# A change to a kernel

A Trainium2 kernel in raw Bass. Each change is traced through the code before it is run; then its result is given, and at the end why.

## The inputs

From the reference program:

~~~python
kernel_name = 'mk_macaron_d1_jaxref_r8_7b21a2'
_drawn_inputs = setup_inputs
def setup_inputs(seed: int=0):
    np.random.seed(seed)
    _w = jnp.asarray
    def _L0_attn_setup():
        import jax, jax.numpy as jnp
        import numpy as np
        HIDDEN = 256
        N_HEADS = 16
        N_KV_HEADS = 4
        HEAD_DIM = 128
        THETA = 10000.0
        MASK_NEG = -2.3819763e+38
        def apply_rotary_emb(x, theta=THETA):
            B, S, H, D = x.shape
            half = D // 2
            freqs = 1.0 / theta ** (jnp.arange(0, D, 2, dtype=jnp.float32) / D)
            ang = jnp.arange(S, dtype=jnp.float32)[:, None] * freqs[None, :]
            cos = jnp.cos(ang)[None, :, None, :]
            sin = jnp.sin(ang)[None, :, None, :]
            xf = x.astype(jnp.float32)
            x1, x2 = (xf[..., :half], xf[..., half:])
            real = x1 * cos - x2 * sin
            imag = x1 * sin + x2 * cos
            return jnp.concatenate([real, imag], axis=-1).astype(x.dtype)
        key = jax.random.key(seed)
        k1, k2, k3 = jax.random.split(key, 3)
        B, S = (2, 256)
        lim_qkv = 1.0 / np.sqrt(HIDDEN)
        lim_o = 1.0 / np.sqrt(N_HEADS * HEAD_DIM)
        x = jax.random.normal(k1, (B, S, HIDDEN), dtype=jnp.float32)
        Wqkv = jax.random.uniform(k2, (HIDDEN, (N_HEADS + 2 * N_KV_HEADS) * HEAD_DIM), minval=-lim_qkv, maxval=lim_qkv, dtype=jnp.float32)
        Wo = jax.random.uniform(k3, (N_HEADS * HEAD_DIM, HIDDEN), minval=-lim_o, maxval=lim_o, dtype=jnp.float32)
        return {'x': x, 'Wqkv': Wqkv, 'Wo': Wo}
    _L0_attn_in = _L0_attn_setup()
    def _L0_ffn_setup():
        import jax, jax.numpy as jnp
        import numpy as np
        B, T, D, F, E, K = (2, 128, 256, 96, 16, 2)
        key = jax.random.key(seed)
        k0, k1, k2, k3, k4 = jax.random.split(key, 5)
        scale = 0.02
        return {'x': jax.random.normal(k0, (B, T, D), dtype=jnp.float32), 'router_w': jax.random.normal(k1, (D, E), dtype=jnp.float32) * scale, 'gate_w': jax.random.normal(k2, (E, D, F), dtype=jnp.float32) * scale, 'up_w': jax.random.normal(k3, (E, D, F), dtype=jnp.float32) * scale, 'down_w': jax.random.normal(k4, (E, F, D), dtype=jnp.float32) * scale}
    _L0_ffn_in = _L0_ffn_setup()
    _d = {'L0_attn_x': _L0_attn_in['x'], 'L0_attn_Wqkv': _L0_attn_in['Wqkv'], 'L0_attn_Wo': _L0_attn_in['Wo'], 'L0_ffn_router_w': _L0_ffn_in['router_w'], 'L0_ffn_gate_w': _L0_ffn_in['gate_w'], 'L0_ffn_up_w': _L0_ffn_in['up_w'], 'L0_ffn_down_w': _L0_ffn_in['down_w']}
    _x0 = _d['L0_attn_x']
    _d['L0_attn_x'] = jax.random.normal(jax.random.fold_in(jax.random.key(seed), 1), (4, 512, 256), dtype=_x0.dtype)
    del _x0
    return _d
def setup_inputs(seed=0):
    import zlib
    import numpy as np
    out = dict(_drawn_inputs(seed))
    spreads = {}
    factors = {'L0_ffn_router_w': 8.0,
     'L0_ffn_gate_w': 7.789,
     'L0_ffn_up_w': 7.719,
     'L0_ffn_down_w': 7.69}
    for name, (base, spread) in spreads.items():
        noise = np.random.default_rng([zlib.crc32(name.encode()), seed]).standard_normal(out[name].shape)
        drawn = base * np.exp(spread * noise) if base else spread * noise
        out[name] = jnp.asarray(drawn.astype(out[name].dtype))
    for name, factor in factors.items():
        out[name] = (out[name] * factor).astype(out[name].dtype)
    return out
~~~

## The kernel

This version passes the check below. Parts that the changes do not touch are left out, as marked.

~~~python
from contextlib import ExitStack
import concourse.bass as bass
import numpy as np
from concourse import mybir
F32 = mybir.dt.float32
F32R = mybir.dt.float32r
BF16 = mybir.dt.bfloat16
I32 = mybir.dt.int32
ALU = mybir.AluOpType
ACT = mybir.ActivationFunctionType
AX_X = mybir.AxisListType.X
P = 128
EPS = 1e-5
class Sizes:
    def __init__(self, x, wqkv, wo, router, gate):
        self.B, self.S, self.D = x
        self.E, _, self.F = gate
        self.EF = self.E * self.F
        self.NC = self.EF // P
        self.T = self.S // P
        self.K = self.D // P
        self.H = wo[0] // P
        self.KV = (wqkv[1] // P - self.H) // 2
        self.G = self.H // self.KV
        self.UG = self.NC
# ... lines 26 to 29 left out
        self.NQ = self.E // self.QE
        self.UF = self.UG + self.UD
# ... lines 32 to 41 stand in the diff
    def sem(name):
        return ctx.enter_context(nc.semaphore(name))
    wF = sb("wF", [P, 2 * z.UF, 512], F32R)
    wA = sb("wA", [P, 2 * z.UA, 512], F32R)
    x = sb("x", [P, B, T, D], F32)
    xf = sb("xf", [P, K, S], F32)
    xh = sb("xh", [P, K, S], F32R)
    xl = sb("xl", [P, K, S], F32R)
    work = sb("work", [P, T * D], F32)
    ident = sb("ident", [P, P], F32)
# ... lines 52 to 58 left out
    with ExitStack() as own:
        stage = sb("stage", [P, 4, 512], F32, own)
# ... lines 61 to 79 stand in the diff
    w_hi = sem("w_hi")
    w_lo_d = sem("w_lo_d")
    w_lo_p = sem("w_lo_p")
# ... lines 83 to 85 left out
    up_done = sem("up_done")
    cb_done = sem("cb_done")
    down_done = sem("down_done")
    silu_done = sem("silu_done")
    sc_done = sem("sc_done")
    h_done = sem("h_done")
    hi_done = sem("hi_done")
    lo_done = sem("lo_done")
    stat_step = sem("stat_step")
    xn_done = sem("xn_done")
    xnT_done = sem("xnT_done")
    xf_done = sem("xf_done")
    xh_done = sem("xh_done")
    xl_done = sem("xl_done")
    logit_done = sem("logit_done")
# ... lines 101 to 104 left out
    combT_done = sem("combT_done")
    ffn_evac = sem("ffn_evac")
    ffn_back = sem("ffn_back")
# ... lines 108 to 119 stand in the diff
    SBANK, TBANK, OBANK, WBANK, JBANK = 0, 3, 5, 6, 7
    def tiles_before(k):
        g, i = divmod(k, T)
        return g * T * (T + 1) // 2 + i * (i + 1) // 2
# ... lines 124 to 127 left out
        return next(d for d in range(1, 9) if bank_of((m - d) % M) == bank_of(m % M))
    KCOL, VCOL = G, G + 1
    LAST_GROUP = UB - T
    LN_GROUP = KV - 2
# ... lines 132 to 167 left out
        first = carried.get((engine, g - 1), [])
# ... lines 169 to 171 left out
    order = [(k, n) for g in range(KV) for w, k, n in group_order("pe", g) if w == "J"]
    JN = len(order)
    def task_count(k, col):
        more, k = divmod(k, UB)
        n = order.index((k, col))
        before = order[:n]
# ... lines 178 to 190 stand in the diff
        return wF[:, set_base(g) + 2 * G + part]
    def v_at(g, part):
        return wF[:, set_base(g) + 2 * G + 2 + part]
    def pT_at(n, part):
# ... lines 195 to 200 stand in the diff
    def wo_w(g, h, part):
        hq = G * g + h
        at = (hq % 2) * D
# ... lines 204 to 206 left out
    AU = z.UA // B
    FIRST = [KCOL, *range(G), VCOL]
    def head_of(engine):
# ... lines 210 to 220 stand in the diff
    def down_w(wt, base, c, k, part):
        at = (c % 2) * D + k * P
# ... lines 223 to 229 stand in the diff
            if b == 1:
                sp.dma_start(ident[:], A["ident"]).then_inc(const_in, 16)
                sp.dma_start(router[:], A["router"]).then_inc(const_in, 16)
                sp.dma_start(revidx[:], A["revidx"]).then_inc(const_in, 16)
                sp.dma_start(identb[:], A["identb"]).then_inc(const_in, 16)
                sp.dma_start(expand[:], A["expand"]).then_inc(const_in, 16)
                sp.dma_start(causal[:], A["causal"]).then_inc(const_in, 16)
            sp.dma_start(x[:, b], A["x"][b]).then_inc(x_in, 16)
            if b == 0:
                for u in range(4):
                    sp.dma_start(stage[:, u], A["wffn"][u]).then_inc(raw_in[u], 16)
# ... lines 241 to 282 stand in the diff
                wA[:, bass.ds((b * AU + j) * 2, 1)].rearrange("p a c -> p (a c)")
            nc.scalar.activation(dst, stage[:, j % 2], ACT.Copy).then_inc(aw_hi, 1)
        def xf_copy(n):
            act.wait_ge(xnT_done, n + 1)
# ... lines 287 to 290 left out
        def x_hi(n):
            for k in range(K):
                nc.scalar.activation(xh[:, k], xf[:, k], ACT.Copy).then_inc(xh_done, 1)
        def logit_exp(n):
            act.wait_ge(lshift_done, n + 1)
            nc.scalar.activation(lg[:, 1], lg[:, 0], ACT.Exp).then_inc(lexp_done, 1)
        def combT_copy(n):
            act.wait_ge(combT_ps, n + 1)
            nc.scalar.activation(combT[:], ps[:, LOG].bitcast(BF16)[:, 0:S], ACT.Copy).then_inc(combT_done, 1)
# ... lines 300 to 311 left out
        def first(n):
            xf_copy(n)
            act.wait_ge(xf_done, n + 1)
            x_hi(n)
            logit_exp(n)
        def evacuate(n):
            act.wait_ge(down_done, (n + 1) * NC)
            nc.scalar.activation(work[:], ps[:, DOWN:DOWN + 2], ACT.Copy, scale=0.5).then_inc(ffn_evac, 1)
        def batch(turn, n, last):
            for c in range(2, NC):
                silu(n, c)
                if c == NC - 1 and not last:
# ... lines 324 to 336 stand in the diff
            silu(n + 1, 0)
            act.wait_ge(cb_done, (n + 1) * z.NQ)
            combT_copy(n + 1)
            h_hi(n + 1, 0)
# ... lines 341 to 350 stand in the diff
            with act.Fori(n0, n0 + B - 1) as n:
# ... lines 352 to 362 stand in the diff
        def task(b, k, col, counts=None):
            c = counts or [JB[i] * b + v for i, v in enumerate(task_count(k, col))]
# ... lines 365 to 367 left out
            act.wait_ge(proj_done, c[0] + 1)
            if col == VCOL:
                if k >= 0:
                    act.wait_ge(pv_done, b * PB + max(tiles_before(g * T - T), 1))
# ... lines 372 to 377 stand in the diff
            scale = 1.0 if col == KCOL else SCALE
            slot = rope_slot(k, col, counts)
            nc.scalar.activation(ropeB[0:HP, slot], ps[HP:P, JBANK], ACT.Copy, scale=scale)
            nc.scalar.activation(ropeB[HP:P, slot], ps[0:HP, JBANK], ACT.Copy, scale=scale).then_inc(proj_act, 1)
        def rope_hi(b, k, col, counts=None):
# ... lines 383 to 408 left out
        def do(b, items):
            for what, k, n in items:
# ... lines 411 to 416 left out
                elif what == "Ja":
                    task(b, k, n)
# ... lines 419 to 453 stand in the diff
            ins.then_inc(stat_step, 1)
            chain["n"] += 1
            dve.wait_ge(stat_step, chain["n"] + chain["loop"])
# ... lines 457 to 463 left out
        def norm_apply(b):
            for t in range(T):
                ins = nc.vector.tensor_scalar(work[:, t * D:(t + 1) * D], xb(b, t), mv[:, 0, t:t + 1], rs[:, 1, t:t + 1],
# ... lines 467 to 472 stand in the diff
                dve.wait_ge(xh_done, K * n + k + 1)
                nc.vector.tensor_tensor(xl[:, k], xf[:, k], xh[:, k].bitcast(F32), ALU.subtract).then_inc(xl_done, 1)
# ... lines 475 to 477 left out
        def route_shift(n):
            dve.wait_ge(logit_done, n + 1)
            L = ps[:, LOG, 0:T * E].rearrange("p (t e) -> p t e", t=T)
            link(nc.vector.tensor_reduce(lm[:, 0], L, AX_X, ALU.max))
            nc.vector.tensor_tensor(lg[:, 0], L, bc(lm[:, 0]), ALU.subtract).then_inc(lshift_done, 1)
# ... lines 483 to 488 left out
        def route_first(n):
            dve.wait_ge(lexp_done, n + 1)
            pick(lg[:, 1], lm[:, 0], lg[:, 2], lg[:, 3])
            link(nc.vector.scalar_tensor_tensor(lg[:, 0], lg[:, 3], -4.0, lg[:, 1], ALU.mult, ALU.add))
        def route_second(n):
            pick(lg[:, 0], lm[:, 1], lg[:, 2], lg[:, 4])
# ... lines 495 to 505 left out
        def norm_stats(b, t):
            nc.vector.bn_stats(stats[:, t], xb(b, t)).then_inc(stat_step, 1)
            chain["n"] += 1
# ... lines 509 to 525 left out
        def rsqrt_step():
            v, y, a, b2 = rs[:, 0], rs[:, 1], rs[:, 2], rs[:, 3]
            link(nc.vector.tensor_tensor(a, y, y, ALU.mult))
            link(nc.vector.scalar_tensor_tensor(b2, a, -0.5, v, ALU.mult, ALU.mult))
            link(nc.vector.scalar_tensor_tensor(y, b2, 1.5, y, ALU.add, ALU.mult))
        def normalise(b):
            for t in range(T):
                ins = nc.vector.tensor_scalar(work[:, t * D:(t + 1) * D], xb(b, t), mv[:, 0, t:t + 1], rs[:, 1, t:t + 1],
                                              ALU.subtract, ALU.mult)
            ins.then_inc(axn_done, 1)
        def ax_los(b):
            for kk in range(K):
                dve.wait_ge(ax_hi, K * b + kk + 1)
                nc.vector.tensor_tensor(xl[:, kk], xf[:, kk], xh[:, kk].bitcast(F32), ALU.subtract).then_inc(ax_lo, 1)
        def task(b, k, col, counts=None):
# ... lines 541 to 586 left out
        def do(b, items):
            for what, k, n in items:
# ... lines 589 to 596 left out
                elif what in ("x_add", "x_add2"):
                    x_add(b, k, 2 * n + (what == "x_add2"))
# ... lines 599 to 605 stand in the diff
                    elif n == T:
                        rsqrt_start()
                        rsqrt_step()
# ... lines 609 to 630 stand in the diff
            with dve.Fori(0, B - 1) as b:
                chain["loop"] = b * PER2
# ... lines 633 to 646 left out
        def first(n, b):
            norm(n, b)
            x_lo(n)
            route_shift(n)
            route_first(n)
            route_second(n)
            route_parts(n)
        def residual(n, b):
            dve.wait_ge(ffn_back, n + 1)
# ... lines 656 to 664 stand in the diff
                    for t in range(T):
                        norm_stats(b + 1, t)
# ... lines 667 to 681 left out
            if not last:
# ... lines 683 to 722 stand in the diff
            cc = n * NC + c
            pool.wait_ge(hi_done, cc + 1)
            if not (type(n) is int and cc < 2):
                pool.wait_ge(down_done, cc - 1)
            nc.gpsimd.tensor_tensor(hl[:, c % 2], stage[:, 2 + c % 2], hh[:, c % 2].bitcast(F32), ALU.subtract).then_inc(lo_done, 1)
# ... lines 728 to 735 stand in the diff
        def attn_w_lo(b, j):
            pool.wait_ge(aw_hi, b * AU + j + 1)
            at = (b * AU + j) * 2
            hi, lo = (wA[:, at + q] if type(b) is int else wA[:, bass.ds(at + q, 1)].rearrange("p a c -> p (a c)") for q in (0, 1))
            nc.gpsimd.tensor_tensor(lo, stage[:, j % 2], hi.bitcast(F32), ALU.subtract).then_inc(aw_lo, 1)
        def ffn(n0):
            h_lo(n0, 0)
            h_lo(n0, 1)
# ... lines 744 to 754 stand in the diff
            c = counts or [JB[i] * b + v for i, v in enumerate(task_count(k, col))]
            g = k // T + 1
            pool.wait_ge(proj_act, c[0] + 1)
# ... lines 758 to 762 left out
        def rope_lo(b, k, col, counts=None):
            c = counts or [JB[i] * b + v for i, v in enumerate(task_count(k, col))]
            g = k // T + 1
            pool.wait_ge(q_hi, c[2] + 1)
            hi, lo = (k_at(g, q) if col == KCOL else q_at(g, col, q) for q in (0, 1))
            nc.gpsimd.tensor_tensor(lo, xf[:, rope_slot(k, col, counts)], hi.bitcast(F32), ALU.subtract).then_inc(q_lo, 1)
        def do(b, items):
# ... lines 770 to 792 stand in the diff
            return nc.tensor.matmul(out, lhsT, rhs, start=start, stop=stop, **kw)
        def transposes(n):
            pe.wait_ge(xn_done, n + 1)
# ... lines 796 to 808 left out
        def comb_transposes(n):
            pe.wait_ge(comb_done, n + 1)
            for t in range(T):
                ins = nc.tensor.transpose(ps[:, LOG].bitcast(BF16)[:, t * P:(t + 1) * P], comb[:, t], identb[:])
            ins.then_inc(combT_ps, 1)
# ... lines 814 to 846 left out
        def back(n):
            pe.wait_ge(ffn_evac, n + 1)
            for t in range(T):
                for k in range(K):
                    at = (t % 2) * D + k * P
# ... lines 852 to 867 stand in the diff
            comb_transposes(n + 1)
# ... lines 869 to 871 left out
            combine(n + 1, 1)
# ... lines 873 to 882 stand in the diff
            down(wd, base, n0, 0)
            with pe.Fori(n0, n0 + B - 1) as n:
# ... lines 885 to 925 stand in the diff
                pe.wait_ge(q_lo, (G + 1) * (KV * b + g) + 2 + h)
# ... lines 927 to 941 left out
        def values_of(b, k, j):
            g, i = divmod(k, T)
            tb = tiles_before(k) + j
            pe.wait_ge(pt_lo, b * PB + tb + 1)
# ... lines 946 to 951 stand in the diff
            o = ps[:, OBANK]
            mm(o, v_at(g, 0)[:, keys], pT_at(tb, 0), j == 0, False)
            mm(o, v_at(g, 1)[:, keys], pT_at(tb, 0), False, False)
            mm(o, v_at(g, 0)[:, keys], pT_at(tb, 1), False, j == i).then_inc(pv_done, 1)
# ... lines 956 to 967 left out
        def do(b, items):
            for what, k, n in items:
# ... lines 970 to 973 left out
                elif what == "V":
# ... lines 975 to 1003 stand in the diff
        L0_attn_x, L0_attn_Wqkv, L0_attn_Wo, L0_ffn_router_w, L0_ffn_gate_w, L0_ffn_up_w, L0_ffn_down_w))
    z = Sizes(x.shape, wqkv.shape, wo.shape, rw.shape, gw.shape)
    B, S, D, T, K, H, KV, G = z.B, z.S, z.D, z.T, z.K, z.H, z.KV, z.G
# ... lines 1007 to 1019 left out
    expand = np.zeros((P, z.E * z.FC), f)
# ... lines 1021 to 1048 left out
~~~

## The check

Each version is built for the chip and then run in the instruction-level simulator with its race detector on. The run must end, and the outputs must be finite and agree with the reference within bounds. A version can fail by a data race, a semaphore race, a deadlock, NaN or inf, wrong values, a read of memory that it has not written, or a refusal by the build. The simulator fills memory that was never written with NaN and refuses most reads of bytes that still belong to an earlier tile.

## Change 1, to the kernel above

~~~diff
--- before.py
+++ after.py
@@ -32,10 +32,10 @@
         self.UQ = self.KV * 3
         self.UO = self.H // 2
         self.UA = self.UQ + self.UO
-def build(nc, A, z, attn=True, ffn2=True):
+def build(nc, A, z):
     with ExitStack() as ctx:
-        program(nc, A, z, ctx, attn, ffn2)
-def program(nc, A, z, ctx, attn, ffn2):
+        program(nc, A, z, ctx)
+def program(nc, A, z, ctx):
     B, S, D, E, T, K, NC, G, KV = z.B, z.S, z.D, z.E, z.T, z.K, z.NC, z.G, z.KV
     def sb(name, shape, dt, at=ctx):
         return at.enter_context(nc.sbuf_tensor("sb_" + name, shape, dt))
@@ -61,19 +61,21 @@
         hh = sb("hh", [P, 2, 512], F32R, own)
         hl = sb("hl", [P, 2, 512], F32R, own)
         expand = sb("expand", [P, z.NQ * P], BF16, own)
+        expand_end = sb("expand_end", [P, P, 2], F32, own)
         combT = sb("combT", [P, S], BF16, own)
         comb = sb("comb", [P, T, P], BF16, own)
         lg = sb("lg", [P, 5, T, E], F32, own)
         lm = sb("lm", [P, 4, T], F32, own)
-    if attn:
-        own = ctx.enter_context(ExitStack())
-        prob = [sb("prob0", [P, G, S - P], F32, own), sb("prob1", [P, G, S], F32, own)]
-        ropeB = sb("ropeB", [P, 2, S], F32, own)
-        nmax = sb("nmax", [P, 2, G], F32, own)
-        ssum = sb("ssum", [P, 2, G], F32, own)
-        rinv = sb("rinv", [P, 4, G], F32, own)
-        cos = sb("cos", [P, S], F32, own)
-        sin = sb("sin", [P, S], F32, own)
+    own = ctx.enter_context(ExitStack())
+    cos = sb("cos", [P, S], F32, own)
+    sin = sb("sin", [P, S], F32, own)
+    prob1 = sb("prob1", [P, G, S], F32, own)
+    prob0 = sb("prob0", [P, G, S - P], F32, own)
+    prob = [prob0, prob1]
+    ropeB = sb("ropeB", [P, 2, S], F32, own)
+    nmax = sb("nmax", [P, 2, G], F32, own)
+    ssum = sb("ssum", [P, 2, G], F32, own)
+    rinv = sb("rinv", [P, 4, G], F32, own)
     ps = ctx.enter_context(nc.psum_tensor("ps", [P, 8, 512], F32))
     GATE, UP, CB, DOWN, MISC, LOG = 0, 1, 2, 3, 5, 7
     raw_in = [sem(f"raw_in{i}") for i in range(4)]
@@ -108,12 +110,12 @@
     x_done = sem("x_done")
     out_done = sem("out_done")
     comb_zero = sem("comb_zero")
-    sems = """aw_lo aw_hi tab_in ax_hi ax_lo axn_done axT_done axf_done proj_done proj_act proj_dve rope_mul rope_sum
-        q_hi q_lo s_done nmax_done exp_done norm_done recip_done pt_done pt_hi pt_lo pv_done a_hi a_lo wo_done xadd_done v_hi v_lo refill""".split()
+    sems = """aw_lo aw_hi tab_in ax_hi ax_lo bx_hi bx_lo bxT_done bxf_done axn_done proj_done proj_act proj_dve rope_mul rope_sum
+        q_hi q_lo s_done nmax_done exp_done recip_done pt_done pt_hi pt_lo pv_done a_hi a_lo wo_done xadd_done v_hi v_lo refill""".split()
     sm = {n: sem(n) for n in sems}
     aw_in = [sem(f"aw_in{i}") for i in range(2)]
-    (aw_lo, aw_hi, tab_in, ax_hi, ax_lo, axn_done, axT_done, axf_done, proj_done, proj_act, proj_dve, rope_mul, rope_sum,
-     q_hi, q_lo, s_done, nmax_done, exp_done, norm_done, recip_done, pt_done, pt_hi, pt_lo, pv_done, a_hi, a_lo, wo_done,
+    (aw_lo, aw_hi, tab_in, ax_hi, ax_lo, bx_hi, bx_lo, bxT_done, bxf_done, axn_done, proj_done, proj_act, proj_dve, rope_mul,
+     rope_sum, q_hi, q_lo, s_done, nmax_done, exp_done, recip_done, pt_done, pt_hi, pt_lo, pv_done, a_hi, a_lo, wo_done,
      xadd_done, v_hi, v_lo, refill) = (sm[n] for n in sems)
     UB = KV * T
     PB = KV * T * (T + 1) // 2
@@ -178,13 +180,13 @@
         dv = sum(c >= 0 for _, c in before)
         vs = sum(c == VCOL for _, c in before)
         full_dv, full_vs = sum(c >= 0 for _, c in order), KV
-        return (K + G + 2 + more * JN + n, G + 2 + more * full_dv + dv,
+        return (G + 2 + more * JN + n, G + 2 + more * full_dv + dv,
                 G + 1 + more * (full_dv - full_vs) + dv - vs, 1 + more * full_vs + vs)
     def rope_slot(k, col, counts):
         return (counts or task_count(k, col))[2] % 2
     JB = JN, (G + 2) * KV, (G + 1) * KV, KV
     def set_base(g):
-        return 24 if g % 2 == 0 else 0
+        return 0 if g % 2 == 0 else 2 * z.UG
     def q_at(g, h, part):
         return wF[:, set_base(g) + 2 * h + part]
     def k_at(g, part):
@@ -195,6 +197,8 @@
         return wF[:, 12 + 2 * (n % 4) + part]
     def a_at(k, part):
         return wF[:, 20 + 2 * (k % 2) + part]
+    def bx_at(kk, part):
+        return wF[:, 2 * z.UG // 2 + 2 * part + kk]
     def qkv_w(g, col, k, part):
         at = (col % 2) * D + k * P
         return wA[:, 2 * (3 * g + col // 2) + part, at:at + P]
@@ -210,11 +214,44 @@
         return [(w, k, n) for w, k, n in group_order(engine, 0) if k >= 0]
     def turn_of(engine):
         return [i for g in range(1, KV + 1) for i in group_order(engine, g)]
+    EXTRA = {
+        "pe": {("V", UB - T - 1, T - 1): "route", ("T", UB - 1, 1): "comb_T"},
+        "act": {("exp", UB - 3, G - 1): "logit_exp", ("pt_hi", UB - 1, 1): "combT"},
+        "dve": {("pt_lo", UB - T - 1, T - 1): "shift", ("recip", UB - 3, 0): "first", ("recip", UB - 2, 0): "second",
+                ("x_add2", UB - 3, 1): "parts"},
+        "pool": {},
+    }
+    RELOAD = {1: [(5, 1, 8)], 2: [(4, 0, 4)], 3: [(3, 1, 4), (6, 4, 8)], 4: []}
     def tail_of(engine):
-        return [(w, k, n) for w, k, n in turn_of(engine) if k < UB and w not in ("ln", "ax_hi", "ax_lo")
-                and not (w in ("J", "Ja", "Jd", "PM", "PL", "rope_hi") and (k >= LAST_GROUP or n < 0))]
+        out, u = [], 0
+        for g in range(1, KV + 1):
+            items = [(w, k, n) for w, k, n in group_order(engine, g) if k < UB
+                     and not (w in ("J", "Ja", "Jd", "PM", "PL", "rope_hi") and k >= LAST_GROUP)]
+            if engine in ("act", "pool"):
+                for more, start, end in RELOAD[g]:
+                    n = len(items)
+                    for j in range(more):
+                        items.insert(n * (start * more + (end - start) * j) // (8 * more) + j, ("reload", 0, u))
+                        u += 1
+            for i in items:
+                out.append(i)
+                if i in EXTRA[engine]:
+                    out.append((EXTRA[engine][i], 0, 0))
+        assert engine in ("pe", "dve") or u == z.UF
+        assert sum(i[0] in EXTRA[engine].values() for i in out) == len(EXTRA[engine])
+        return out
     def ffn_w(turn, u, part):
-        return wF[:, 2 * u + part] if turn == 0 or u >= z.UG else wA[:, 2 * u + part]
+        if turn == 0:
+            return wF[:, 2 * u + part]
+        return wA[:, 2 * u + part] if u < z.UG else wF[:, 2 * (u - z.UG) + part]
+    EARLY = z.UG * 3 // 4
+    W_LO_P = z.UF // 2
+    def reload_slot(u):
+        return work[:, (u % 2) * 512:(u % 2) * 512 + 512] if u < EARLY else stage[:, u % 2]
+    def projected(g):
+        return G + 2 + JN * (B - 1) + sum(n >= 0 and k < g * T for k, n in order)
+    AX_AT = [order.index((LN_GROUP * T + next(k for k, n in order if n == -1) - LN_GROUP * T, -1 - kk)) for kk in range(K)]
+    assert AX_AT[-1] <= JN - (G + 3)
     def gu_w(wt, c, which, k, part):
         at = (2 * which + k) * P
         return wt[:, 2 * c + part, at:at + P]
@@ -223,7 +260,6 @@
         return wt[:, 2 * (base + c // 2) + part, at:at + P]
     chain = {"n": 0, "loop": 0}
     block = ctx.enter_context(nc.Block())
-    N1 = B
     @block.sync
     def _(sp):
         for b in range(B):
@@ -241,42 +277,46 @@
         for u in range(4, z.UF):
             sp.wait_ge(w_lo_p if u % 2 else w_lo_d, (u - 4) // 2 + 1)
             sp.dma_start(stage[:, u % 4], A["wffn"][u]).then_inc(raw_in[u % 4], 16)
-        if attn:
-            sp.wait_ge(w_lo_d, z.UF // 2)
-            sp.wait_ge(w_lo_p, z.UF // 2)
+        sp.wait_ge(w_lo_d, z.UF // 2)
+        sp.wait_ge(w_lo_p, z.UF // 2)
+        for j in range(AU):
+            if j >= 2:
+                sp.wait_ge(aw_lo, j - 1)
+            sp.dma_start(stage[:, j % 2], A["wattn"][j]).then_inc(aw_in[j % 2], 16)
+        with sp.Fori(1, B) as b:
             for j in range(AU):
-                if j >= 2:
-                    sp.wait_ge(aw_lo, j - 1)
-                sp.dma_start(stage[:, j % 2], A["wattn"][j]).then_inc(aw_in[j % 2], 16)
-            with sp.Fori(1, B) as b:
-                for j in range(AU):
-                    sp.wait_ge(aw_lo, b * AU + max(j - 1, 0))
-                    sp.dma_start(stage[:, j % 2], A["wattn"][bass.ds(b * AU + j, 1)].rearrange("a p c -> p (a c)"))\
-                      .then_inc(aw_in[j % 2], 16)
-            sp.wait_ge(down_done, B * NC)
-            sp.wait_ge(lo_done, B * NC)
-            sp.dma_start(cos[:], A["cos"]).then_inc(tab_in, 16)
-            sp.dma_start(sin[:], A["sin"]).then_inc(tab_in, 16)
-        if ffn2:
-            sp.wait_ge(xadd_done, B * UB * G)
-            sp.dma_start(expand[:], A["expand"]).then_inc(refill, 16)
-            for u in range(z.UF):
-                if u >= 4:
-                    sp.wait_ge(w_lo_p if u % 2 else w_lo_d, z.UF // 2 + (u - 4) // 2 + 1)
-                sp.dma_start(stage[:, u % 4], A["wffn"][u]).then_inc(raw_in[u % 4], 16)
-            for b in range(B):
-                sp.wait_ge(x_done, N1 + b + 1)
-                sp.dma_start(A["out"][b], x[:, b]).then_inc(out_done, 16)
-        else:
-            for b in range(B):
-                sp.wait_ge(xadd_done, B * UB * G) if attn else sp.wait_ge(x_done, b + 1)
-                sp.dma_start(A["out"][b], x[:, b]).then_inc(out_done, 16)
+                sp.wait_ge(aw_lo, b * AU + max(j - 1, 0))
+                sp.dma_start(stage[:, j % 2], A["wattn"][bass.ds(b * AU + j, 1)].rearrange("a p c -> p (a c)"))\
+                  .then_inc(aw_in[j % 2], 16)
+        sp.wait_ge(aw_lo, z.UA)
+        sp.dma_start(cos[:], A["cos"]).then_inc(tab_in, 16)
+        sp.dma_start(sin[:], A["sin"]).then_inc(tab_in, 16)
+        for u in range(z.UF):
+            if u == 0:
+                sp.wait_ge(proj_done, G + 2 + JN * (B - 2) + AX_AT[-1] + 1)
+            elif u == EARLY:
+                sp.wait_ge(q_lo, (G + 1) * KV * B)
+            if u % EARLY >= 2:
+                sp.wait_ge(w_lo_p, W_LO_P + u - 1)
+            sp.dma_start(reload_slot(u), A["wffn"][u]).then_inc(raw_in[u % 2], 16)
+        sp.wait_ge(pt_done, (B - 1) * PB + tiles_before(UB - 1))
+        sp.dma_start(expand[:], A["expand"]).then_inc(refill, 16)
+        for b in range(B):
+            sp.wait_ge(x_done, B + b + 1)
+            sp.dma_start(A["out"][b], x[:, b]).then_inc(out_done, 16)
         sp.wait_ge(out_done, 16 * B)
     @block.scalar
     def _(act):
-        def weights_hi(turn, u):
-            act.wait_ge(raw_in[u % 4], 16 * (u // 4 + 1 + turn * len(range(u % 4, z.UF, 4))))
-            nc.scalar.activation(ffn_w(turn, u, 0), stage[:, u % 4], ACT.Copy).then_inc(w_hi, 1)
+        def weights_hi(u):
+            act.wait_ge(raw_in[u % 4], 16 * (u // 4 + 1))
+            nc.scalar.activation(ffn_w(0, u, 0), stage[:, u % 4], ACT.Copy).then_inc(w_hi, 1)
+        def reload_hi(u):
+            act.wait_ge(raw_in[u % 2], 16 * (len(range(u % 2, z.UF, 4)) + u // 2 + 1))
+            if u < z.UG:
+                act.wait_ge(proj_done, projected(u // 3))
+            else:
+                act.wait_ge(pv_done, (B - 1) * PB + tiles_before(LAST_GROUP))
+            nc.scalar.activation(ffn_w(1, u, 0), reload_slot(u), ACT.Copy).then_inc(w_hi, 1)
         def attn_w_hi(b, j):
             act.wait_ge(aw_in[j % 2], 16 * (len(range(j % 2, AU, 2)) * b + j // 2 + 1))
             dst = wA[:, 2 * (AU * b + j)] if type(b) is int else \
@@ -324,13 +364,20 @@
                     act.wait_ge(up_done, (n + 1) * NC)
                     act.wait_ge(xf_done, n + 2)
                     x_hi(n + 1)
-                if turn == 0 and attn and c % 2 and (c - 3) // 2 < AU:
-                    attn_w_hi(n, (c - 3) // 2)
+                if turn == 0 and c - 2 < AU:
+                    attn_w_hi(n, c - 2)
                 if c == 6 and not last:
                     xf_copy(n + 1)
+                if turn == 0 and last:
+                    bridge(c)
                 h_hi(n, c)
+                if turn == 0 and last and c == NC - 2:
+                    task(0, -1, FIRST[0], counts=[0, 0, 0, 0])
                 if c == 8 and not last:
                     logit_exp(n + 1)
+            if last and turn == 0:
+                bridge_end(n)
+                return
             if last:
                 evacuate(n)
                 return
@@ -341,10 +388,36 @@
             evacuate(n)
             silu(n + 1, 1)
             h_hi(n + 1, 1)
+        def bridge(c):
+            if c == 6:
+                act.wait_ge(bxT_done, 1)
+                act.wait_ge(logit_done, B)
+                act.wait_ge(xl_done, K * B)
+                nc.scalar.activation(xf[:], ps[:, MISC:MISC + 2], ACT.Copy).then_inc(bxf_done, 1)
+            if c == 8:
+                act.wait_ge(bxf_done, 1)
+                act.wait_ge(up_done, (B - 1) * NC + c)
+                for kk in range(K):
+                    nc.scalar.activation(bx_at(kk, 0), xf[:, kk], ACT.Copy).then_inc(bx_hi, 1)
+            if c == NC - 1:
+                rope_hi(0, -1, FIRST[0], counts=[0, 0, 0, 0])
+        def bridge_end(n):
+            for r in range(1, G + 1):
+                task(0, -1, FIRST[r], counts=[r, r, r, 0])
+                if r == 1:
+                    act.wait_ge(up_done, (n + 1) * NC)
+                    for kk in range(K):
+                        nc.scalar.activation(xh[:, kk], bx_at(kk, 0).bitcast(F32), ACT.Copy).then_inc(ax_hi, 1)
+                if r == 2:
+                    evacuate(n)
+                rope_hi(0, -1, FIRST[r], counts=[r, r, r, 0])
+            task(0, -1, VCOL, counts=[G + 1, G + 1, G + 1, 0])
         def ffn(n0):
-            first(n0)
+            if n0 == 0:
+                first(n0)
             silu(n0, 0)
-            combT_copy(n0)
+            if n0 == 0:
+                combT_copy(n0)
             h_hi(n0, 0)
             silu(n0, 1)
             h_hi(n0, 1)
@@ -352,11 +425,12 @@
                 batch(n0 // B, n, False)
             batch(n0 // B, n0 + B - 1, True)
         def ax_copy(b, kk, n):
-            act.wait_ge(proj_done, n + 1)
-            if not (type(b) is int and b < 0):
-                act.wait_ge(ax_lo, K * (b + 1))
-                act.wait_ge(q_lo, (G + 1) * (KV * b + KV))
-            nc.scalar.activation(xf[:, kk], ps[:, JBANK], ACT.Copy).then_inc(proj_act, 1)
+            last = type(b) is int and b == B - 1
+            act.wait_ge(xnT_done if last and kk == K - 1 else proj_done, B + 1 if last and kk == K - 1 else n + 1)
+            act.wait_ge(ax_lo, K * (b + 1))
+            act.wait_ge(q_lo, (G + 1) * (KV * b + KV))
+            nc.scalar.activation(xf[:, kk], ps[:, JBANK], ACT.Copy)\
+              .then_inc(xf_done if last and kk == K - 1 else proj_act, 1)
         def ax_his(b):
             for kk in range(K):
                 nc.scalar.activation(xh[:, kk], xf[:, kk], ACT.Copy).then_inc(ax_hi, 1)
@@ -372,6 +446,8 @@
                 nc.scalar.activation(v_at(g, 0), ps[:, JBANK], ACT.Copy).then_inc(proj_act, 1)
                 return
             r = c[2]
+            if type(r) is int and r == 0:
+                act.wait_ge(cb_done, B * z.NQ)
             if not (type(r) is int and r < 2):
                 act.wait_ge(rope_sum, r - 1)
             act.wait_ge(proj_dve, c[1] + 1)
@@ -419,35 +495,27 @@
                 elif what == "rope_hi":
                     rope_hi(b, k, n)
                 elif what == "ax_hi":
-                    c = task_count(LN_GROUP * T, -K)[0]
-                    act.wait_ge(proj_act, JN * b + c + 1)
-                    ax_his(b)
-        def attention():
-            act.wait_ge(down_done, B * NC)
-            act.wait_ge(lo_done, B * NC)
-            for kk in range(K):
-                ax_copy(-1, kk, kk)
-            act.wait_ge(proj_act, K)
-            ax_his(0)
-            for n, col in enumerate(FIRST):
-                task(0, -1, col, counts=[K + n, n, n, 0])
-                if col != VCOL:
-                    rope_hi(0, -1, col, counts=[K + n, n, n, 0])
-            do(0, head_of("act"))
-            with act.Fori(0, B - 1) as b:
-                do(b, turn_of("act"))
-            do(B - 1, tail_of("act"))
+                    if type(b) is int and b == B - 1:
+                        act.wait_ge(xf_done, B + 1)
+                        x_hi(B)
+                    else:
+                        act.wait_ge(proj_act, JN * b + G + 2 + AX_AT[-1] + 1)
+                        ax_his(b)
+                elif what == "reload":
+                    reload_hi(n)
+                elif what == "logit_exp":
+                    logit_exp(B)
+                elif what == "combT":
+                    act.wait_ge(q_lo, (G + 1) * KV * B)
+                    combT_copy(B)
         for u in range(z.UF):
-            weights_hi(0, u)
+            weights_hi(u)
         ffn(0)
-        if attn:
-            attention()
-        if ffn2:
-            for u in range(z.UF):
-                if u == 0:
-                    act.wait_ge(xadd_done, B * UB * G)
-                weights_hi(1, u)
-            ffn(B)
+        do(0, head_of("act"))
+        with act.Fori(0, B - 1) as b:
+            do(b, turn_of("act"))
+        do(B - 1, tail_of("act"))
+        ffn(B)
     @block.vector
     def _(dve):
         def link(ins):
@@ -467,6 +535,7 @@
                                               ALU.subtract, ALU.mult)
             ins.then_inc(xn_done, 1)
         def xb(b, t):
+            b = b % B if type(b) is int else b
             return x[:, b, t] if type(b) is int else x[:, bass.ds(b, 1), t].rearrange("p a d -> p (a d)")
         def x_lo(n):
             for k in range(K):
@@ -599,7 +668,7 @@
                 elif what == "Jd":
                     task(b, k, n)
                 elif what == "ax_lo":
-                    ax_los(b + 1)
+                    x_lo(B) if type(b) is int and b == B - 1 else ax_los(b + 1)
                 elif what == "ln":
                     if n < T:
                         norm_stats(b + 1, n)
@@ -609,22 +678,23 @@
                     else:
                         rsqrt_step()
                         rsqrt_step()
-                        dve.wait_ge(proj_done, JN * b + K)
-                        normalise(b + 1)
+                        if type(b) is int and b == B - 1:
+                            dve.wait_ge(w_lo_p, W_LO_P + EARLY)
+                            norm_apply(b + 1)
+                        else:
+                            dve.wait_ge(proj_done, JN * b + 1)
+                            normalise(b + 1)
+                elif what == "shift":
+                    dve.wait_ge(q_lo, (G + 1) * KV * B)
+                    link(nc.vector.memset(comb[:], 0.0))
+                    route_shift(B)
+                elif what == "first":
+                    route_first(B)
+                elif what == "second":
+                    route_second(B)
+                elif what == "parts":
+                    route_parts(B)
         def attention():
-            dve.wait_ge(down_done, B * NC)
-            dve.wait_ge(lo_done, B * NC)
-            dve.wait_ge(tab_in, 32)
-            dve.wait_ge(x_done, B)
-            for t in range(T):
-                norm_stats(0, t)
-            rsqrt_start()
-            for _ in range(3):
-                rsqrt_step()
-            normalise(0)
-            ax_los(0)
-            for n, col in enumerate(FIRST):
-                task(0, -1, col, counts=[K + n, n, n, 0])
             chain["loop"] = 0
             do(0, head_of("dve"))
             per, PER2 = chain["n"], T + 9 + 9
@@ -656,9 +726,44 @@
             xs = x[:, b].rearrange("p t d -> p (t d)") if type(b) is int else \
                 x[:, bass.ds(b, 1)].rearrange("p a t d -> p (a t d)")
             nc.vector.tensor_tensor(xs, xs, ps[:, MISC:MISC + 2].rearrange("p a c -> p (a c)"), ALU.add).then_inc(x_done, 1)
-        def batch(n, b, last):
+        def bridge(c):
+            if c == 2:
+                for t in range(T):
+                    norm_stats(0, t)
+                rsqrt_start()
+            if c == 3:
+                for _ in range(3):
+                    rsqrt_step()
+            if c == 4:
+                normalise(0)
+            if c == 8:
+                for kk in range(K):
+                    dve.wait_ge(bx_hi, kk + 1)
+                    nc.vector.tensor_tensor(bx_at(kk, 1), xf[:, kk], bx_at(kk, 0).bitcast(F32), ALU.subtract).then_inc(bx_lo, 1)
+            if c == NC - 2:
+                dve.wait_ge(tab_in, 32)
+                task(0, -1, FIRST[0], counts=[0, 0, 0, 0])
+        def bridge_end(n, b):
+            for r in range(1, G + 1):
+                task(0, -1, FIRST[r], counts=[r, r, r, 0])
+                if r == 2:
+                    dve.wait_ge(up_done, (n + 1) * NC)
+                    for kk in range(K):
+                        nc.vector.tensor_copy(xl[:, kk], bx_at(kk, 1).bitcast(F32)).then_inc(ax_lo, 1)
+                rope_lo(r - 1)
+                if r == G:
+                    residual(n, b)
+            task(0, -1, VCOL, counts=[G + 1, G + 1, G + 1, 0])
+            rope_lo(G)
+        def rope_lo(r):
+            dve.wait_ge(q_hi, r + 1)
+            hi, lo = (k_at(0, q) if FIRST[r] == KCOL else q_at(0, FIRST[r], q) for q in (0, 1))
+            nc.vector.tensor_tensor(lo, xf[:, r % 2], hi.bitcast(F32), ALU.subtract).then_inc(q_lo, 1)
+        def batch(turn, n, b, last):
             for c in range(2, NC):
                 h(n, c)
+                if last and turn == 0:
+                    bridge(c)
                 if last:
                     continue
                 if c == 2:
@@ -683,40 +788,34 @@
                 x_lo(n + 1)
                 h(n + 1, 0)
                 h(n + 1, 1)
-            residual(n, b)
+            if last and turn == 0:
+                bridge_end(n, b)
+            else:
+                residual(n, b)
         def ffn(n0):
-            first(n0, 0)
+            if n0 == 0:
+                first(n0, 0)
             h(n0, 0)
             h(n0, 1)
             per = chain["n"]
             with dve.Fori(0, B - 1) as b:
                 chain["loop"] = b * PER
-                batch(b + n0, b, False)
+                batch(n0 // B, b + n0, b, False)
             assert chain["n"] - per == PER, chain["n"] - per
             chain["n"] += (B - 2) * PER
             chain["loop"] = 0
-            batch(n0 + B - 1, B - 1, True)
+            batch(n0 // B, n0 + B - 1, B - 1, True)
         PER = T + 9 + 9 + 1 + 6 + 5 + 9
         nc.vector.memset(comb[:], 0.0).then_inc(comb_zero, 1)
         dve.wait_ge(comb_zero, 1)
         dve.wait_ge(x_in, 16 * B)
         dve.wait_ge(const_in, 96)
-        def weights_lo(turn):
-            for u in range(0, z.UF, 2):
-                dve.wait_ge(w_hi, turn * z.UF + u + 1)
-                nc.vector.tensor_tensor(ffn_w(turn, u, 1), stage[:, u % 4], ffn_w(turn, u, 0).bitcast(F32), ALU.subtract)\
-                  .then_inc(w_lo_d, 1)
-        weights_lo(0)
+        for u in range(0, z.UF, 2):
+            dve.wait_ge(w_hi, u + 1)
+            nc.vector.tensor_tensor(ffn_w(0, u, 1), stage[:, u % 4], ffn_w(0, u, 0).bitcast(F32), ALU.subtract).then_inc(w_lo_d, 1)
         ffn(0)
-        if attn:
-            attention()
-        if ffn2:
-            dve.wait_ge(xadd_done, B * UB * G)
-            dve.wait_ge(refill, 16)
-            nc.vector.memset(comb[:], 0.0).then_inc(comb_zero, 1)
-            dve.wait_ge(comb_zero, 2)
-            weights_lo(1)
-            ffn(B)
+        attention()
+        ffn(B)
     @block.gpsimd
     def _(pool):
         def h_lo(n, c):
@@ -728,8 +827,11 @@
         def batch(turn, n, last):
             for c in range(2, NC):
                 h_lo(n, c)
-                if turn == 0 and attn and c % 2 and (c - 3) // 2 < AU:
-                    attn_w_lo(n, (c - 3) // 2)
+                if turn == 0 and c - 2 < AU:
+                    attn_w_lo(n, c - 2)
+                if turn == 0 and last and c == NC - 2:
+                    pool.wait_ge(tab_in, 32)
+                    rope(0, -1, FIRST[0], counts=[0, 0, 0, 0])
             if not last:
                 h_lo(n + 1, 0)
                 h_lo(n + 1, 1)
@@ -744,11 +846,12 @@
             with pool.Fori(n0, n0 + B - 1) as n:
                 batch(n0 // B, n, False)
             batch(n0 // B, n0 + B - 1, True)
-        def weights_lo(turn):
-            for u in range(1, z.UF, 2):
-                pool.wait_ge(w_hi, turn * z.UF + u + 1)
-                nc.gpsimd.tensor_tensor(ffn_w(turn, u, 1), stage[:, u % 4], ffn_w(turn, u, 0).bitcast(F32), ALU.subtract)\
-                  .then_inc(w_lo_p, 1)
+        def weights_lo(u):
+            pool.wait_ge(w_hi, u + 1)
+            nc.gpsimd.tensor_tensor(ffn_w(0, u, 1), stage[:, u % 4], ffn_w(0, u, 0).bitcast(F32), ALU.subtract).then_inc(w_lo_p, 1)
+        def reload_lo(u):
+            pool.wait_ge(w_hi, z.UF + u + 1)
+            nc.gpsimd.tensor_tensor(ffn_w(1, u, 1), reload_slot(u), ffn_w(1, u, 0).bitcast(F32), ALU.subtract).then_inc(w_lo_p, 1)
         def rope(b, k, col, counts=None):
             if col < 0 or col == VCOL:
                 return
@@ -770,23 +873,20 @@
             for what, k, n in items:
                 if what == "PM":
                     rope(b, k, n)
+                elif what == "PL":
+                    rope_lo(b, k, n)
                 else:
-                    rope_lo(b, k, n)
-        weights_lo(0)
+                    reload_lo(n)
+        for u in range(1, z.UF, 2):
+            weights_lo(u)
         ffn(0)
-        if attn:
-            pool.wait_ge(tab_in, 32)
-            for n, col in enumerate(FIRST):
-                if col != VCOL:
-                    rope(0, -1, col, counts=[K + n, n, n, 0])
-                    rope_lo(0, -1, col, counts=[K + n, n, n, 0])
-            do(0, head_of("pool"))
-            with pool.Fori(0, B - 1) as b:
-                do(b, turn_of("pool"))
-            do(B - 1, tail_of("pool"))
-        if ffn2:
-            weights_lo(1)
-            ffn(B)
+        for r in range(1, G + 1):
+            rope(0, -1, FIRST[r], counts=[r, r, r, 0])
+        do(0, head_of("pool"))
+        with pool.Fori(0, B - 1) as b:
+            do(b, turn_of("pool"))
+        do(B - 1, tail_of("pool"))
+        ffn(B)
     @block.tensor
     def _(pe):
         def mm(out, lhsT, rhs, start, stop, **kw):
@@ -852,16 +952,30 @@
                     ins = nc.tensor.transpose(ps[:, MISC + t // 2, at:at + P], work[:, k * S + t * P:k * S + (t + 1) * P], ident[:])
             ins.then_inc(ffn_back, 1)
         def batch(wt, wd, base, n, last):
+            to_attention = last and n == B - 1
             for c in range(2, NC):
                 gate_up(wt, n, c)
                 combine(n, c)
+                if to_attention and c >= NC - 2:
+                    first_task(c - (NC - 2))
                 down(wd, base, n, c - 1)
-                if not last and c == 5:
+                if c == 5 and not last:
                     transposes(n + 1)
+                if c == 5 and to_attention:
+                    pe.wait_ge(axn_done, 1)
+                    for kk in range(K):
+                        for t in range(T):
+                            ins = nc.tensor.transpose(ps[:, MISC + kk, t * P:(t + 1) * P],
+                                                      work[:, t * D + kk * P:t * D + (kk + 1) * P], ident[:])
+                    ins.then_inc(bxT_done, 1)
                 if not last and c == 7:
                     route(n + 1)
+            if to_attention:
+                first_task(2)
             if last:
                 down(wd, base, n, NC - 1)
+                if to_attention:
+                    first_task(3)
                 back(n)
                 return
             gate_up(wt, n + 1, 0)
@@ -873,10 +987,12 @@
             back(n)
             down(wd, base, n + 1, 0)
         def ffn(wt, wd, base, n0):
-            transposes(n0)
-            route(n0)
+            if n0 == 0:
+                transposes(n0)
+                route(n0)
             gate_up(wt, n0, 0)
-            comb_transposes(n0)
+            if n0 == 0:
+                comb_transposes(n0)
             combine(n0, 0)
             gate_up(wt, n0, 1)
             combine(n0, 1)
@@ -885,41 +1001,53 @@
                 batch(wt, wd, base, n, False)
             batch(wt, wd, base, n0 + B - 1, True)
         def bank_free(c):
+            if type(c[0]) is int and c[0] == 0:
+                return pe.wait_ge(combT_done, B)
             pe.wait_ge(proj_act, c[0])
             pe.wait_ge(proj_dve, c[1])
         def ax_transposes(b, kk, c):
-            pe.wait_ge(axn_done, b + 1)
+            last = type(b) is int and b == B
+            pe.wait_ge(xn_done if last else axn_done, b + 1)
             bank_free(c)
             for t in range(T):
                 ins = nc.tensor.transpose(ps[:, JBANK, t * P:(t + 1) * P], work[:, t * D + kk * P:t * D + (kk + 1) * P], ident[:])
-            ins.then_inc(proj_done, 1)
+            ins.then_inc(xnT_done if last and kk == K - 1 else proj_done, 1)
+        def first_task(r):
+            if r == 0:
+                pe.wait_ge(aw_lo, z.UA)
+                pe.wait_ge(bx_lo, K)
+            task(0, -1, FIRST[r], counts=[r, r, r, 0])
         def task(b, k, col, counts=None):
             c = counts or [JB[i] * b + v for i, v in enumerate(task_count(k, col))]
             if col < 0:
                 return ax_transposes(b + 1, -1 - col, c)
             bank_free(c)
             g = (k // T + 1) % KV
-            bx = b + (k // T + 1) // KV
-            pe.wait_ge(ax_lo, K * bx + K)
+            if k >= 0:
+                pe.wait_ge(ax_lo, K * (b + (k // T + 1) // KV) + K)
+            xh_k = lambda kk, tok=slice(0, S): (xh[:, kk] if k >= 0 else bx_at(kk, 0))[:, tok]
+            xl_k = lambda kk, tok=slice(0, S): (xl[:, kk] if k >= 0 else bx_at(kk, 1))[:, tok]
             if col == VCOL:
                 for t in range(T):
                     o, tok = ps[:, JBANK, t * P:(t + 1) * P], slice(t * P, (t + 1) * P)
                     for kk in range(K):
-                        mm(o, xh[:, kk, tok], qkv_w(g, col, kk, 0), kk == 0, False)
-                        mm(o, xh[:, kk, tok], qkv_w(g, col, kk, 1), False, False)
-                        ins = mm(o, xl[:, kk, tok], qkv_w(g, col, kk, 0), False, kk == K - 1)
+                        mm(o, xh_k(kk, tok), qkv_w(g, col, kk, 0), kk == 0, False)
+                        mm(o, xh_k(kk, tok), qkv_w(g, col, kk, 1), False, False)
+                        ins = mm(o, xl_k(kk, tok), qkv_w(g, col, kk, 0), False, kk == K - 1)
             else:
                 o = ps[:, JBANK]
                 for kk in range(K):
-                    mm(o, qkv_w(g, col, kk, 0), xh[:, kk], kk == 0, False)
-                    mm(o, qkv_w(g, col, kk, 1), xh[:, kk], False, False)
-                    ins = mm(o, qkv_w(g, col, kk, 0), xl[:, kk], False, kk == K - 1)
+                    mm(o, qkv_w(g, col, kk, 0), xh_k(kk), kk == 0, False)
+                    mm(o, qkv_w(g, col, kk, 1), xh_k(kk), False, False)
+                    ins = mm(o, qkv_w(g, col, kk, 0), xl_k(kk), False, kk == K - 1)
             ins.then_inc(proj_done, 1)
         def scores_of(b, k, h):
             g, i = divmod(k, T)
             m = k * G + h
             if not (type(b) is int and b == 0 and m < 3):
                 pe.wait_ge(exp_done, b * UB * G + m - bank_before(m) + 1)
+            elif m == 0:
+                pe.wait_ge(h_done, B * NC)
             if h == 0 and i == 0:
                 pe.wait_ge(q_lo, (G + 1) * (KV * b + g) + 1)
             if i == 0:
@@ -946,6 +1074,8 @@
             if j == 0:
                 if not (type(b) is int and b == 0 and k == 0):
                     pe.wait_ge(a_lo, b * UB + k)
+                else:
+                    pe.wait_ge(x_done, B)
                 if i == 0:
                     pe.wait_ge(proj_dve, (G + 2) * (KV * b + g) + G + 2)
             keys = slice(j * P, (j + 1) * P)
@@ -975,29 +1105,27 @@
                     values_of(b, k, n)
                 elif what == "W":
                     project(b, k, n)
+                elif what == "J":
+                    task(b, k, n)
+                elif what == "route":
+                    route(B)
                 else:
-                    task(b, k, n)
-        def attention():
-            pe.wait_ge(x_done, B)
-            pe.wait_ge(aw_lo, z.UA)
-            for kk in range(K):
-                ax_transposes(0, kk, [kk, 0])
-            for n, col in enumerate(FIRST):
-                task(0, -1, col, counts=[K + n, n, n, 0])
-            do(0, head_of("pe"))
-            with pe.Fori(0, B - 1) as b:
-                do(b, turn_of("pe"))
-            do(B - 1, tail_of("pe"))
+                    comb_transposes(B)
         pe.wait_ge(const_in, 96)
         pe.wait_ge(w_lo_d, z.UF // 2)
         pe.wait_ge(w_lo_p, z.UF // 2)
         ffn(wF, wF, z.UG, 0)
-        if attn:
-            attention()
-        if ffn2:
-            pe.wait_ge(w_lo_d, z.UF // 2 * 2)
-            pe.wait_ge(w_lo_p, z.UF // 2 * 2)
-            ffn(wA, wF, z.UG, B)
+        for r in (G, G + 1):
+            first_task(r)
+        do(0, head_of("pe"))
+        with pe.Fori(0, B - 1) as b:
+            do(b, turn_of("pe"))
+        do(B - 1, tail_of("pe"))
+        pe.wait_ge(w_lo_p, W_LO_P + z.UF)
+        pe.wait_ge(refill, 16)
+        pe.wait_ge(exp_done, B * UB * G)
+        pe.wait_ge(pt_lo, B * PB)
+        ffn(wA, wF, 0, B)
 def layouts(L0_attn_x, L0_attn_Wqkv, L0_attn_Wo, L0_ffn_router_w, L0_ffn_gate_w, L0_ffn_up_w, L0_ffn_down_w):
     f = np.float32
     x, wqkv, wo, rw, gw, uw, dw = (np.asarray(a) for a in (
~~~

### Trace

**1. Hunks in order.**
- `attn` and `ffn2` arguments are removed.
- SBUF: `expand_end` is added, and the overlaid attention buffers are reordered to `cos`, `sin`, `prob1`, `prob0`, `ropeB`, then the small ones.
- Semaphores: `bx_hi/bx_lo/bxT_done/bxf_done` are added; `axT_done/axf_done/norm_done` go.
- `task_count` loses its leading K, `set_base` is swapped to 0/24, and `bx_at` takes wF slots 12..15.
- `EXTRA`, `RELOAD`, `reload_slot`, `projected` and `AX_AT` are new, and turn-1 down weights move to wF 0..11.
- sync: tables load after `aw_lo`, weights reload early through `work` and `stage`, `expand` reloads early.
- scalar, vector, gpsimd and tensor: a bridge runs the first six projections inside the last FFN batch, and the tail runs the reload and the next routing.

**2. Sizes.** B=4, T=4, K=2, G=4, KV=4, NC=12, UG=12, UF=18, UA=20, AU=5, JN=26, UB=16, EARLY=9. `stage` is bytes 0..8192 of the overlay, `hh` ..12288, `hl` ..16384. Taking NQ=4 (FC=32 makes E*FC = 512), `expand` is ..17408, `expand_end` ..18432, `combT` ..19456, `comb` ..20480, `lg` ..21760, then `lm`. Over it lie `cos` 0..2048, `sin` ..4096, `prob1` ..12288, `prob0` ..18432, `ropeB` ..22528. Growth is 1 KiB at most.

**3. Do the tables hit live stage bytes?** They take `stage[0]` and `stage[1]`. FFN hidden values use `stage[:, 2 + c % 2]`. Attention weights use `j % 2`, and `sp.wait_ge(aw_lo, z.UA)` comes after all of them; they are converted at c=2..6 of each batch, 5 × 4 = 20. That wait closes it.

**4. `ropeB` over `combT`, `comb`, `lg`.** The first scalar write follows `act.wait_ge(cb_done, B * z.NQ)`, so all combines have read `combT`. The write also follows `proj_done`, whose first task waited `combT_done, B`, so `comb` was transposed. `lg` was last used before `comb` was complete.

**5. `bx_at` over live gate/up weights?** Slots 12..15 hold chunks 6 and 7. Scalar waits `up_done, (B - 1) * NC + c` = 44, so chunks 0..7 of the last batch are done. K of group 0 goes to slots 8 and 9 (chunk 4), Q to 0..7, V to 10 and 11 (chunk 5): all finished chunks. The old base 24 would have hit down weights 24..35, which explains the swap.

**6. Bridge inputs.** Vector `normalise(0)` at c=4 rewrites `work` after the earlier `residual` saw `ffn_back`. The tensor engine waits `axn_done, 1`, then transposes into banks 5 and 6, whose reader `residual` preceded the normalise. Scalar overwrites `xf` after `bxT_done`, `logit_done, B` (4) and `xl_done, K * B` (8). Vector reads `xf` at c=8 and the first projection waits `bx_lo, K`, so the later rope write to `xf` is behind that read. `evacuate` writes `work` after scalar has seen `bxT_done`.

**7. Does the bridge lock?** Tensor c=10 needs `bx_lo`, hence scalar's c=8 and gate/up 0..7: issued. `first_task(1)` at c=11 needs `proj_act` 1 and `proj_dve` 1, which the c=10 tasks of scalar and vector give. `first_task(2)` needs 2; scalar's `task(1)` gives it. Chunk 11 then reaches `down` because `h_hi(11)` precedes `bridge_end`. Scalar's `evacuate` at r=2 needs that `down`, which tensor issues after `first_task(2)` and before `first_task(3)`. `back` needs `ffn_evac`. Vector's `residual` sits after its r=4 task, whose matmul comes after `back`. No cycle appears.

**8. Handover of `xh`, `xl` and PSUM.** Both copies wait `up_done` 48. Scores into bank 0 wait `h_done, B * NC`, which also frees banks 1 and 2. Banks 3 and 4 are free by `ffn_evac`, and values into bank 5 wait `x_done, B`. Bank 7 waits `combT_done, B`.

**9. Reload through `work`.** Sync waits proj_done 6 + 52 + AX_AT + 1, the last transpose of `work` in trip 2. Chunk u≥2 waits w_lo_p 9+u-1, so chunk u-2 is consumed. `norm_apply` waits 18, chunks 0..8 consumed. For u=9 and 10 `u % EARLY` is 0 and 1: no such wait. Can u=9 share `raw_in[1]` with u=7 in flight? One semaphore for two DMAs would let partial counts pass a wait, as the Trainium skill's page "DMA: Bandwidth & Descriptors" warns. u=9 first waits q_lo 80; gpsimd places `reload` 5..8 in the first half of group 2, ahead of that group's last `PL`, so the 80th increment implies 7 and 8 were consumed, provided `PL` items lie there. The order lists are left out.

**10. Could gpsimd block on u=9 before the last `PL`?** Its group 3 list puts `reload` 9 near the front. If a `PL` were carried into group 3, sync would wait for q_lo 80 and gpsimd for chunk 9. Whether any is carried stands in unseen lines. The `ax_copy` wait on all 80 shows only that the ropes end before that copy. This stays a residual risk.

**11. `projected` counts only n≥0.** Would ax transposes inflate proj_done? They feed the copies that overwrite `xf` and then `xh` for the next batch, and `ax_copy` waits for every rope of the batch, so they likely follow the group's projections in the order lists, which are left out. Eighteen tasks then come first and `projected(3)` = 6+78+18 is exact. Moving kk=1 to `xnT_done` drops one increment, but nothing with `k >= LAST_GROUP` remains in the tail to miss it.

**12. Destinations.** u<12 fills wA 2u, group u//3, after those projections. u≥12 fills wF 0..11, the set of group 2, after `pv_done` covers tiles before k=12. Group 3 is at 24..35. Turn 1 uses `ffn(wA, wF, 0, B)`, base 0, matching. u≥9 passes through `stage[0..1]`, only `cos` and `sin`, dead after q_lo 80. raw_in counts restart from 5 on both semaphores, as `len(range(u % 2, z.UF, 4))` gives.

**13. Early routing.** `expand` lies inside `prob0`; the wait is `pt_done` through k=14, the last even tile. `comb` is cleared after q_lo 80 and linked. `logit_exp` waits the shift, `combT_copy` waits q_lo 80. `xn_done`, `xnT_done`, `xf_done` all reach B+1=5. Bank 7 was emptied by the xf copy. Before turn 1, tensor waits `exp_done` (banks 0..2), `pt_lo` (banks 3, 4), the weights and `refill`.

**14. Weighing.** The riskiest access is the reload of chunks 9 and 10 into `cos`/`sin` bytes; `sp.wait_ge(q_lo, (G + 1) * KV * B)` closes it. The only open matter is a deadlock through unseen item orders. No printed line yields a fault, so the forecast is that the version passes.

Verdict before the run: it passes the check (chance of passing: 77 in 100).

### Result

The version deadlocked.

~~~text
DeadlockException: Deadlock detected!
simulate(): machine quiescent with 15 timeline(s) still parked — deadlock:
  Core 0: ACT waits for SP, SP waits for PL, PL waits for ACT.
  The program has branches, so an instruction said to be still to come may never run.
  Core 0: ACT is stuck at I-2029 (EventSemaphore, just before kernel.py:319): raw_in0 (Sem100) is 176 and must be >= 192. SP I-177 (DMACopy, kernel.py:301) would add 16
~~~

## Trying a fix

ACT wants `raw_in0` at 192 = 16 × (5 + 6 + 1), so it stands in `reload_hi(12)`; 176 means chunk 10 landed. Chunk 11 was converted, so SP is at chunk 12's wait for `w_lo_p` 9 + 11 = 20, chunks 0..10. Chunk 9 was loaded after `q_lo` 80, so every `PL` is over and Pool has only reloads left. Group 3's projections are filtered out, so Pool's list there is likely empty. The first tuple inserts 9, 10, 11. The second recomputes `n = len(items)` as 3 and puts chunk 12 at 3 * 24 // 48 + 0 = 1: before chunk 10. Pool then waits for chunk 12's `w_hi`, closing the cycle. The new `items.insert` line with that recount set it off. Positions need one original length and an offset counting all reloads inserted in the group. Weakening SP's wait would expose an unread slot. The other groups have at most one tuple.

~~~diff
--- before.py
+++ after.py
@@ -229,8 +229,8 @@
                      and not (w in ("J", "Ja", "Jd", "PM", "PL", "rope_hi") and k >= LAST_GROUP)]
             if engine in ("act", "pool"):
+                n, u0 = len(items), u
                 for more, start, end in RELOAD[g]:
-                    n = len(items)
                     for j in range(more):
-                        items.insert(n * (start * more + (end - start) * j) // (8 * more) + j, ("reload", 0, u))
+                        items.insert(n * (start * more + (end - start) * j) // (8 * more) + u - u0, ("reload", 0, u))
                         u += 1
             for i in items:
~~~

Original positions never decrease across the two tuples and the offset grows by one per reload, so both engines see 9..17 in ascending order even with an empty list; Pool converts chunk 10 and SP gets 20. Groups 1 and 2 keep their positions. On ACT chunks 12..17 may move up to two items later, which only delays their `pv_done` wait. The run had not reached the expand reload or the second FFN, so a hidden fault there is the main risk. Chance of passing: 77 in 100.

The patched version passed the check.

The run bears out that the reload order caused the deadlock: with one original length and an offset that counts all the group's reloads, the check passes. Pool's empty group 3 list was a guess at left-out lines, though only that length puts chunk 12 before chunk 10. The patched version was not run on a chip. The patch cures the fault, adds no wait and gives up no part of the change.

## Why change 1 failed

A wait on a consumer's running count, computed from a chunk's place in the load order, names that chunk only while the consumer takes chunks in the order in which they are loaded. Before the change one plain ascending loop, `weights_lo(turn)`, fixed that order on gpsimd. The computed insertion replaced it and kept no such order. A chip would hang too (not run): by the code these are ordinary semaphore waits, and the DMA page says the issuing sequencer waits before dispatch.

The trace in hindsight. Step 9 went wrong. It said "Chunk u≥2 waits w_lo_p 9+u-1, so chunk u-2 is consumed". That holds only if gpsimd consumes the chunks in ascending order, and this was assumed.

No step ran the printed `items.insert` arithmetic for each engine's list. Only g=3 has two segments, and the filter `k >= LAST_GROUP` pointed to a short list on gpsimd, so the empty list was the case to try.

Step 10 came near, asking whether gpsimd could block, but looked for a carried `PL` behind chunk 9. That is a different circle, and the result does not show it. Step 14 rightly left open a deadlock through item orders, but its "No printed line yields a fault" was false, and so was the forecast of a pass. Step 1 has a slip that plays no part in the fault: on the tensor engine only four of the six projections run inside the last FFN batch, and `for r in (G, G + 1):` issues the other two after `ffn`. The assertion `u == z.UF` checks the number of reloads, not their order. The patched version leaves that assertion as it was and mends the positions.

To carry over. Where items are inserted into per-engine lists by computed index in several segments, run the arithmetic for each engine's list, the empty one included. Check that a wait which counts consumed chunks sees them in the order in which they are loaded.
